# Second PSUM bank for the weighted-value sums, three rotating banks for the side tiles, and the two output-projection tiles merged into one

A Trainium2 kernel in raw Bass, reviewed for correctness before it was run.

## The reference

~~~python
import numpy as np
import jax
import jax.numpy as jnp
def _softmax(x, axis=-1):
    return jax.nn.softmax(x, axis=axis)
def _gelu(x):
    return jax.nn.gelu(x, approximate=True)
def _silu(x):
    return jax.nn.silu(x)
def _sigmoid(x):
    return jax.nn.sigmoid(x)
def _layernorm(x, axis=-1, eps=1e-05):
    m = jnp.mean(x, axis=axis, keepdims=True)
    v = jnp.var(x, axis=axis, keepdims=True)
    return (x - m) / jnp.sqrt(v + eps)
def _scatter_add(tgt, idx, src, axis=0):
    return tgt.at[idx].add(src)
def _segment_sum(src, seg, n):
    return jax.ops.segment_sum(src, seg, n)
kernel_name = 'mk_lm_tower_d1_tok_ids768_r4_59d24d'
def setup_inputs(seed: int=0):
    np.random.seed(seed)
    _w = jnp.asarray
    def _rec_inputs():
        import jax
        import jax.numpy as jnp
        _rk = jax.random.key(seed)
        x = jax.random.randint(jax.random.fold_in(_rk, 1), (8, 256), 0, 70, jnp.int32)
        return x
    x = _rec_inputs()
    def _L0_tok_setup():
        import jax, jax.numpy as jnp
        import numpy as np
        import math
        D_MODEL = 192
        BASE = D_MODEL // 3
        def positional_encoding(seq_length, d_model, dtype=jnp.float32):
            pos = jnp.arange(seq_length, dtype=dtype)[:, None]
            i_even = jnp.arange(0, d_model, 2, dtype=dtype)
            inv = jnp.exp(-(i_even / d_model) * math.log(10000.0))
            ang = pos * inv
            pe = jnp.stack([jnp.sin(ang), jnp.cos(ang)], axis=-1)
            return pe.reshape(seq_length, d_model)
        key = jax.random.key(seed)
        k_tok, k_c, k_s, k_q, k_sp = jax.random.split(key, 5)
        tokens = jax.random.randint(k_tok, (64, 512), 0, 70, dtype=jnp.int64)
        scale = 1.0
        color_W = jax.random.normal(k_c, (4, BASE), dtype=jnp.float32) * scale
        shape_W = jax.random.normal(k_s, (4, BASE), dtype=jnp.float32) * scale
        quantity_W = jax.random.normal(k_q, (4, BASE), dtype=jnp.float32) * scale
        special_W = jax.random.normal(k_sp, (6, D_MODEL), dtype=jnp.float32) * scale
        return {'tokens': tokens, 'color_W': color_W, 'shape_W': shape_W, 'quantity_W': quantity_W, 'special_W': special_W}
    _L0_tok_all = _L0_tok_setup()
    _L0_tok_in = {k: v for k, v in _L0_tok_all.items() if k in ('color_W', 'shape_W', 'quantity_W', 'special_W')}
    del _L0_tok_all
    def _L0_attn_setup():
        import jax, jax.numpy as jnp
        import numpy as np
        B, N, DIM = (16, 577, 192)
        HEADS, HEAD_DIM = (12, 64)
        QKV_DIM = HEADS * HEAD_DIM
        MAX_REL = 14
        TABLE_ROWS = 2 * MAX_REL + 2
        def _rel_indices(n, max_rel):
            m = n - 1
            side = int(m ** 0.5)
            r = np.arange(m)
            dv = r[None, :] // side - r[:, None] // side
            dh = r[None, :] % side - r[:, None] % side
            iv = np.clip(dv, -max_rel, max_rel) + max_rel + 1
            ih = np.clip(dh, -max_rel, max_rel) + max_rel + 1
            iv = np.pad(iv, ((1, 0), (1, 0)))
            ih = np.pad(ih, ((1, 0), (1, 0)))
            return (jnp.asarray(iv), jnp.asarray(ih))
        key = jax.random.key(seed)
        ks = jax.random.split(key, 8)
        return {'x': jax.random.normal(ks[0], (B, N, DIM), jnp.float32), 'qkv_w': jax.random.normal(ks[1], (3 * QKV_DIM, DIM), jnp.float32) * 0.02, 'proj_w': jax.random.normal(ks[2], (DIM, QKV_DIM), jnp.float32) * 0.02, 'proj_b': jnp.zeros((DIM,), jnp.float32), 'tab_kv': jax.random.normal(ks[3], (TABLE_ROWS, HEAD_DIM), jnp.float32) * 0.02, 'tab_kh': jax.random.normal(ks[4], (TABLE_ROWS, HEAD_DIM), jnp.float32) * 0.02, 'tab_vv': jax.random.normal(ks[5], (TABLE_ROWS, HEAD_DIM), jnp.float32) * 0.02, 'tab_vh': jax.random.normal(ks[6], (TABLE_ROWS, HEAD_DIM), jnp.float32) * 0.02}
    _L0_attn_all = _L0_attn_setup()
    _L0_attn_in = {k: v for k, v in _L0_attn_all.items() if k in ('qkv_w', 'proj_w', 'proj_b', 'tab_kv', 'tab_kh', 'tab_vv', 'tab_vh')}
    del _L0_attn_all
    def _L0_ffn_setup():
        import jax, jax.numpy as jnp
        import numpy as np
        B, S, D_IN, D_HID, D_OUT = (32, 128, 192, 768, 192)
        key = jax.random.key(seed)
        k1, k2, k3, k4 = jax.random.split(key, 4)
        init_k = float(np.sqrt(1.0 / D_IN))
        init_k2 = float(np.sqrt(1.0 / D_HID))
        x = jax.random.normal(k1, (B, S, D_IN), dtype=jnp.float32)
        in_weight = jax.random.uniform(k2, (D_HID, D_IN), dtype=jnp.float32, minval=-init_k, maxval=init_k)
        in_bias = jax.random.uniform(k3, (D_HID,), dtype=jnp.float32, minval=-init_k, maxval=init_k)
        out_weight = jax.random.uniform(k4, (D_HID, D_OUT), dtype=jnp.float32, minval=-init_k2, maxval=init_k2)
        return {'x': x, 'in_weight': in_weight, 'in_bias': in_bias, 'out_weight': out_weight}
    _L0_ffn_all = _L0_ffn_setup()
    _L0_ffn_in = {k: v for k, v in _L0_ffn_all.items() if k in ('in_weight', 'in_bias', 'out_weight')}
    del _L0_ffn_all
    return {'x': x, 'L0_tok_color_W': _L0_tok_in['color_W'], 'L0_tok_shape_W': _L0_tok_in['shape_W'], 'L0_tok_quantity_W': _L0_tok_in['quantity_W'], 'L0_tok_special_W': _L0_tok_in['special_W'], 'L0_attn_qkv_w': _L0_attn_in['qkv_w'], 'L0_attn_proj_w': _L0_attn_in['proj_w'], 'L0_attn_proj_b': _L0_attn_in['proj_b'], 'L0_attn_tab_kv': _L0_attn_in['tab_kv'], 'L0_attn_tab_kh': _L0_attn_in['tab_kh'], 'L0_attn_tab_vv': _L0_attn_in['tab_vv'], 'L0_attn_tab_vh': _L0_attn_in['tab_vh'], 'L0_ffn_in_weight': _L0_ffn_in['in_weight'], 'L0_ffn_in_bias': _L0_ffn_in['in_bias'], 'L0_ffn_out_weight': _L0_ffn_in['out_weight']}
def reference(x, L0_tok_color_W, L0_tok_shape_W, L0_tok_quantity_W, L0_tok_special_W, L0_attn_qkv_w, L0_attn_proj_w, L0_attn_proj_b, L0_attn_tab_kv, L0_attn_tab_kh, L0_attn_tab_vv, L0_attn_tab_vh, L0_ffn_in_weight, L0_ffn_in_bias, L0_ffn_out_weight):
    import jax
    import jax.numpy as jnp
    def _L0_tok_ref(tokens, color_W, shape_W, quantity_W, special_W):
        import jax, jax.numpy as jnp
        import numpy as np
        import math
        D_MODEL = 192
        BASE = D_MODEL // 3
        def positional_encoding(seq_length, d_model, dtype=jnp.float32):
            pos = jnp.arange(seq_length, dtype=dtype)[:, None]
            i_even = jnp.arange(0, d_model, 2, dtype=dtype)
            inv = jnp.exp(-(i_even / d_model) * math.log(10000.0))
            ang = pos * inv
            pe = jnp.stack([jnp.sin(ang), jnp.cos(ang)], axis=-1)
            return pe.reshape(seq_length, d_model)
        B, S = tokens.shape
        d_model = special_W.shape[1]
        t = jnp.minimum(tokens, 63)
        color = t // 16
        shape = t % 16 // 4
        quantity = t % 4
        feat_emb = jnp.concatenate([color_W[color], shape_W[shape], quantity_W[quantity]], axis=-1)
        sp_idx = jnp.clip(tokens - 64, 0, special_W.shape[0] - 1)
        spec_emb = special_W[sp_idx]
        emb = jnp.where((tokens < 64)[..., None], feat_emb, spec_emb)
        pe = positional_encoding(S, d_model, dtype=emb.dtype)
        out = emb * jnp.asarray(math.sqrt(d_model), emb.dtype) + pe[None, :, :]
        return out
    def _L0_attn_ref(x, qkv_w, proj_w, proj_b, tab_kv, tab_kh, tab_vv, tab_vh):
        import jax, jax.numpy as jnp
        import numpy as np
        B, N, DIM = (16, 577, 192)
        HEADS, HEAD_DIM = (12, 64)
        QKV_DIM = HEADS * HEAD_DIM
        MAX_REL = 14
        TABLE_ROWS = 2 * MAX_REL + 2
        def _rel_indices(n, max_rel):
            m = n - 1
            side = int(m ** 0.5)
            r = np.arange(m)
            dv = r[None, :] // side - r[:, None] // side
            dh = r[None, :] % side - r[:, None] % side
            iv = np.clip(dv, -max_rel, max_rel) + max_rel + 1
            ih = np.clip(dh, -max_rel, max_rel) + max_rel + 1
            iv = np.pad(iv, ((1, 0), (1, 0)))
            ih = np.pad(ih, ((1, 0), (1, 0)))
            return (jnp.asarray(iv), jnp.asarray(ih))
        b, n, _ = x.shape
        scale = HEAD_DIM ** (-0.5)
        qkv = (x @ qkv_w.T).reshape(b, n, 3, HEADS, HEAD_DIM).transpose(2, 0, 3, 1, 4)
        q, k, v = (qkv[0], qkv[1], qkv[2])
        attn = jnp.einsum('bhqd,bhkd->bhqk', q, k) * scale
        iv, ih = _rel_indices(n, MAX_REL)
        r_p_k = tab_kv[iv] + tab_kh[ih]
        attn = attn + jnp.einsum('bhqd,qkd->bhqk', q, r_p_k) * scale
        attn = jax.nn.softmax(attn, axis=-1)
        out = jnp.einsum('bhqk,bhkd->bhqd', attn, v)
        r_p_v = tab_vv[iv] + tab_vh[ih]
        out = out + jnp.einsum('bhqk,qkd->bhqd', attn, r_p_v)
        out = out.transpose(0, 2, 1, 3).reshape(b, n, QKV_DIM)
        return out @ proj_w.T + proj_b
    def _L0_ffn_ref(x, in_weight, in_bias, out_weight):
        import jax, jax.numpy as jnp
        import numpy as np
        B, S, D_IN, D_HID, D_OUT = (32, 128, 192, 768, 192)
        lead = x.shape[:-1]
        xt = x.reshape(-1, in_weight.shape[1])
        h = jax.nn.gelu(jnp.einsum('td,hd->th', xt, in_weight) + in_bias, approximate=False)
        out = jnp.einsum('th,ho->to', h, out_weight)
        return out.reshape(*lead, out_weight.shape[1])
    h = _L0_tok_ref(x, L0_tok_color_W, L0_tok_shape_W, L0_tok_quantity_W, L0_tok_special_W)
    h = h + _L0_attn_ref(_layernorm(h, axis=-1), L0_attn_qkv_w, L0_attn_proj_w, L0_attn_proj_b, L0_attn_tab_kv, L0_attn_tab_kh, L0_attn_tab_vv, L0_attn_tab_vh)
    h = h + _L0_ffn_ref(_layernorm(h, axis=-1), L0_ffn_in_weight, L0_ffn_in_bias, L0_ffn_out_weight)
    return h
_drawn_inputs = setup_inputs
def setup_inputs(seed=0):
    import zlib
    import numpy as np
    out = dict(_drawn_inputs(seed))
    spreads = {'L0_attn_proj_b': (0.0, 0.8)}
    factors = {'L0_attn_qkv_w': 8.0,
     'L0_attn_proj_w': 8.0,
     'L0_attn_tab_kv': 8.0,
     'L0_attn_tab_kh': 8.0,
     'L0_attn_tab_vv': 22.815,
     'L0_attn_tab_vh': 23.41,
     'L0_ffn_in_weight': 4.162,
     'L0_ffn_in_bias': 8.0,
     'L0_ffn_out_weight': 3.911}
    for name, (base, spread) in spreads.items():
        noise = np.random.default_rng([zlib.crc32(name.encode()), seed]).standard_normal(out[name].shape)
        drawn = base * np.exp(spread * noise) if base else spread * noise
        out[name] = jnp.asarray(drawn.astype(out[name].dtype))
    for name, factor in factors.items():
        out[name] = (out[name] * factor).astype(out[name].dtype)
    return out
~~~

## The kernel before

This version passed the check below.

Parts that the change does not touch are left out, as marked.

~~~python
from contextlib import ExitStack
import math
import numpy as np
import concourse.bass as bass
from concourse import mybir
F32 = mybir.dt.float32
F32R = mybir.dt.float32r
I32 = mybir.dt.int32
ALU = mybir.AluOpType
ACT = mybir.ActivationFunctionType
AX = mybir.AxisListType
B, S, D = 8, 256, 192
H, DH = 12, 64
HALF = H // 2
PAIRS = H // 2
HID = 768
DA, DB = 128, D - 128
TC = S // 128
SIDE = int((S - 1) ** 0.5)
ROWS = (S - 1) // SIDE
MAX_REL = 14
REL = ROWS + SIDE
AUG = DH + REL
NGRP = ROWS + SIDE
VOCAB = 70
EPS = 1e-5
SCALE = DH ** -0.5
RPT, CPT = 5, 5
R_TILES = [range(g, min(g + RPT, ROWS)) for g in range(0, ROWS, RPT)]
C_TILES = [range(g, g + CPT) for g in range(0, SIDE, CPT)]
RN, CN = PAIRS * SIDE, PAIRS * ROWS
NTOK = S * B
CHUNK = H * DH
def plan(with_tail, with_front):
    steps = [[] for _ in range(H)]
    def put(s, *tiles):
        steps[s] += tiles
    tail = lambda s, *tiles: put(s, *tiles) if with_tail else None
    front = lambda s, *tiles: put(s, *tiles) if with_front else None
    front(0, ("x", 0))
    tail(0, ("c0", 0))
    front(1, ("k", 0), ("k", 1))
    tail(1, ("c0", 1))
    front(2, ("k", 2), ("q", 0))
    tail(2, ("c0", 2))
    front(3, ("q", 1), ("q", 2))
    tail(3, ("r1", 0))
    front(4, ("a", 0), ("a", 1))
    tail(4, ("r1", 1), ("r1", 2))
    front(5, ("a", 2), ("a", 3))
    tail(5, ("r1", 3), ("c1", 0))
    front(6, ("b", 0), ("b", 1))
    tail(6, ("c1", 1))
    tail(7, ("c1", 2))
    front(7, ("b", 2), ("v", 0))
    tail(8, ("o", 0))
    front(8, ("v", 1))
    tail(9, ("o", 1))
    put(9, ("r0", 0))
    put(10, ("r0", 1), ("r0", 2))
    front(10, ("v", 2))
    put(11, ("r0", 3))
    front(11, ("v", 3))
    return steps
TILES = {"x": 1, "q": 3, "k": 3, "a": len(R_TILES), "b": len(C_TILES), "v": 4,
         "r0": len(R_TILES), "c0": len(C_TILES), "r1": len(R_TILES), "c1": len(C_TILES), "o": TC}
FRONT = ("x", "q", "k", "a", "b", "v")
TAIL = ("c0", "r1", "c1", "o")
FRONT_TILES = sum(TILES[k] for k in FRONT)
OWN_TILES = TILES["r0"]
MERGED = sum(TILES.values())
FRONT_DMAS = 6
G_BANKS = 4
ON_ACT = {"x", "q", "k", "a", "b", "v"}
ON_DVE = {"x", "v", "r0", "c0", "r1", "c1", "o"}
class Batch:
    def __init__(self, k, i=None):
        self.k, self.i = k, i
        self.par = k % 2
    def at(self, n, c=0):
        if self.i is None:
            return n * self.k + c
        return self.i * (2 * n) + (n * self.k + c)
    def half(self, n, c=0):
        if self.i is None:
            return n * (self.k // 2) + c
        return self.i * n + (n * (self.k // 2) + c)
    def after(self, d):
        return Batch(self.k + d, self.i)
    def exists(self, d):
        return self.i is not None or 0 <= self.k + d < B
TURN, WEIGH = 2, 3
def behind(b, s, lag, do):
    if lag <= s < H + lag:
        do(b, s - lag)
    elif s < lag and b.exists(-1):
        do(b.after(-1), H + s - lag)
def wait(eng, sem, value):
    if not isinstance(value, int) or value > 0:
        eng.wait_ge(sem, value)
def high_low(eng, low, whole, high):
    return eng.tensor_tensor(low, whole, high.bitcast(F32), ALU.subtract)
def build(nc, tok, etab, pe, qkw, proj_w, proj_b, key_rel, key_t0, val_rel, val_t0, key_hot, val_hot,
          ident_in, w1_in, b1_in, w2_in, out):
    with ExitStack() as ctx:
        def sb(name, shape, dt=F32):
            return ctx.enter_context(nc.sbuf_tensor(name, shape, dt))
        def sem(name):
            return ctx.enter_context(nc.semaphore(name))
        bank = [ctx.enter_context(nc.psum_tensor(f"bank{n}", [128, 512], F32)) for n in range(8)]
        score_bank, pt_bank, u_bank, g_bank = bank[0:2], bank[2], bank[3], bank[4:8]
        ident = sb("ident", [128, 128])
        iota_i = sb("iota_i", [128, 1], I32)
        iota_f = sb("iota_f", [128, 1])
        eps_sb = sb("eps_sb", [128, 1])
        wa_hi = sb("wa_hi", [DA, 3 * H * DH], F32R)
        wa_lo = sb("wa_lo", [DA, 3 * H * DH], F32R)
        wb_hi = sb("wb_hi", [2 * DB, 3 * H * DH], F32R)
        wb_lo = sb("wb_lo", [2 * DB, 3 * H * DH], F32R)[DB:2 * DB]
        val_sb = sb("val_sb", [3 * REL, (NGRP + 1) * DH], F32R)
        pw_sb = sb("pw_sb", [128, PAIRS, D])
        pb_sb = sb("pb_sb", [128, D])
        key_rel_sb = sb("key_rel_sb", [128, NGRP + 2, 64])
        key_t0_sb = sb("key_t0_sb", [128, 2])
        key_t0s = sb("key_t0s", [128, 1])
        val_t0_sb = sb("val_t0_sb", [1, 2, DH])
        val_t0s = sb("val_t0s", [1, DH])
        b1_sb = sb("b1_sb", [128, HID // 128])
        h_sb = sb("h_sb", [128, B * TC, D])
        stats = sb("stats", [128, B * TC, 6])
        mv = sb("mv", [128, B * TC, 2])
# ... lines 132 to 138 left out
        Q = [sb(f"Q{p}", [AUG, H, S]) for p in range(2)]
        K = [sb(f"K{p}", [128, H, S]) for p in range(2)]
# ... lines 141 to 147 left out
        P = [sb(f"P{p}", [128, TC, S]) for p in range(3)]
        PT_hi = [sb(f"PT_hi{p}", [128, TC, S], F32R) for p in range(2)]
        PT_lo = [sb(f"PT_lo{p}", [128, TC, S], F32R) for p in range(2)]
        OT = [sb(f"OT{p}", [128, PAIRS, S]) for p in range(2)]
        WT = [sb(f"WT{f}", [3 * REL, HALF, S], F32R) for f in range(2)]
# ... lines 153 to 161 left out
        w1a_dram, w1b_dram = (nc.dram_tensor(n, shape, F32, kind="Internal").ap() for n, shape in
# ... lines 163 to 223 left out
        o_sent = [sem(f"o_sent{p}") for p in range(2)]
        def in_order(b, steps, first, before):
            seq = list(before)
            out_steps = []
            for tl in steps:
                cur = []
                for kind, j in tl:
                    tb = b.after(1) if kind in FRONT else b.after(-1) if kind in TAIL else b
                    n = len(seq) - G_BANKS
                    cur.append((tb, kind, j, (first + n) % G_BANKS, seq[n]))
                    seq.append((tb, kind, j))
                out_steps.append(cur)
            return out_steps
        def tiles(b):
            if b.i is None and b.k == 0:
                first, before = FRONT_TILES, [(b, "v", j) for j in range(4)]
            else:
                first = 2 * FRONT_TILES + OWN_TILES + (b.k - 1) * MERGED
                before = [(b.after(-1), "r0", 2), (b, "v", 2), (b.after(-1), "r0", 3), (b, "v", 3)]
            return in_order(b, plan(b.exists(-1), b.exists(1)), first, before)
        first_front = [[tile for tile in tl if tile[1] in FRONT]
                       for tl in in_order(Batch(-1), [[t for t in tl if t[0] in FRONT] for tl in plan(False, True)],
                                          0, [None] * G_BANKS)]
        beside_last = [(Batch(B - 1 if kind == "r0" else B - 2), kind, j)
                       for step in plan(True, False) for kind, j in step]
        last_tail = in_order(Batch(B), [[t for t in tl if t[0] in TAIL] for tl in plan(True, False)],
                             2 * FRONT_TILES + OWN_TILES + (B - 2) * MERGED + len(beside_last),
                             beside_last[-G_BANKS:])
        whole, upper, lower = slice(0, 128), slice(0, 64), slice(64, 128)
        chunks = []
        for part in (1, 0, 2):
            cols = slice(part * CHUNK, part * CHUNK + CHUNK)
            chunks.append((qkw[0:DA, cols], [whole], wa_hi[:, cols], wa_lo[:, cols], whole))
            chunks.append((qkw[DA:D, cols], [upper, lower], wb_hi[:, cols], wb_lo[:, cols], lower))
# ... lines 258 to 260 left out
        def _(sp):
# ... lines 262 to 273 left out
            sp.dma_start(hot_sb, val_hot.rearrange("(t p) f -> p t f", p=128)).then_inc(ld_hot_v, 16)
            sp.dma_start(K[0][DH:AUG, :, :], key_hot.unsqueeze(1).to_broadcast([REL, H, S])).then_inc(ld_hot, 16)
            sp.dma_start(pb_sb[:], proj_b.partition_broadcast(128)).then_inc(ld_proj, 16)
            sp.dma_start(pw_sb[:], proj_w.rearrange("(r p) n -> p r n", p=128)).then_inc(ld_proj, 16)
            sp.dma_start(b1_sb[:], b1_in).then_inc(ld_b1, 16)
            for dst, src in ((w1a_dram, w1_in[0:DA, :]),
# ... lines 280 to 282 left out
            for n in range(3):
                sp.dma_start(val_raw[REL * n:REL * n + REL], val_rel).then_inc(ld_val, 16)
            def known(value):
                return value if isinstance(value, int) else sp.snap(value)
            def place_front(b):
                qk_used = known(b.at(H, -H))
                ready = [known(b.at(n, n)) for n in (TILES["q"], 1, TILES["a"], TILES["b"])]
                wait(sp, scores_ready, qk_used)
                for src, dst, staged, n, sent in ((k_pair, K, k_ready, ready[1], k_sent),
                                                  (q_pair, Q, moved["q"], ready[0], front_dma)):
                    sp.wait_ge(staged, n)
                    for e in range(2):
                        sp.dma_start(dst[b.par][0:DH, e::2, :], src[64 * e:64 * e + 64, :, :]).then_inc(sent, 16)
                for src, kind, r0, n, ev in ((a_stage, "a", DH, ROWS, ready[2]), (b_stage, "b", DH + ROWS, SIDE, ready[3])):
                    sp.wait_ge(moved[kind], ev)
                    for e in range(2):
                        sp.dma_start(Q[b.par][r0:r0 + n, e::2, :], src[32 * e:32 * e + n, :, :]).then_inc(front_dma, 16)
            place_front(Batch(0))
            sp.wait_ge(val_split, 2)
            sp.dma_start(K[1][DH:AUG, :, :], key_hot.unsqueeze(1).to_broadcast([REL, H, S])).then_inc(ld_hot, 16)
            for k in range(1, B):
                place_front(Batch(k))
            sp.wait_ge(scores_ready, H * (B - 1))
            sp.dma_start(w2_sb, w2_in.rearrange("(m p) n -> p m n", p=128)).then_inc(ld_w2, 16)
            sp.wait_ge(filled["v"], TILES["v"] * B)
            sp.wait_ge(in_dram, 48)
            for src, dst in ((w1a_dram, w1a_lo), (w1b_dram, w1b_lo)):
# ... lines 310 to 319 left out
        def _(pool):
            pool.iota(iota_i[:], [[0, 1]], base=0, channel_multiplier=1).then_inc(iota_done, 1)
            pool.memset(key_rel_sb[:], 0.0).then_inc(zeroed, 1)
            for n, (_, _, hi, lo, rows) in enumerate(chunks):
                pool.wait_ge(raw_hi, n + 1)
                if n > 0:
                    pool.wait_ge(raw_lo, n)
                high_low(pool, lo, raw[n][rows], hi[rows]).then_inc(raw_lo, 1)
            pool.wait_ge(raw_lo, len(chunks))
            pool.wait_ge(ld_hot_v, 16)
            for p in range(2):
                for t in range(TC):
                    pool.tensor_copy(V_hi[p][:, t, :, DH:AUG],
                                     hot_sb[:, t, :].unsqueeze(1).to_broadcast([128, H, REL])).then_inc(hot_placed, 1)
            pool.wait_ge(ld_val, 48)
            pool.tensor_copy(val_sb[:], val_raw).then_inc(val_split, 1)
            pool.wait_ge(val_split, 1)
            high_low(pool, val_sb[2 * REL:3 * REL], val_raw[2 * REL:3 * REL],
                     val_sb[2 * REL:3 * REL]).then_inc(val_split, 1)
            pool.wait_ge(val_split, 2)
            def add_bias(b):
                pool.wait_ge(hn_ready, b.at(1, 1))
                o = h_sb[:, bass.ds(b.at(TC), TC), :]
                pool.tensor_tensor(o, o, pb_sb[:].unsqueeze(1).to_broadcast([128, TC, D]),
                                   ALU.add).then_inc(bias_added, 1)
            def scale(b, h):
                pool.wait_ge(rden_ready, b.at(H, h + 1))
# ... lines 347 to 353 left out
            def split_w1(n, hi, lo):
# ... lines 355 to 357 left out
                pool.wait_ge(ffn_hi, n + 1)
                high_low(pool, lo, lo.bitcast(F32), hi).then_inc(ffn_split, 1)
            pool.wait_ge(ld_proj, 32)
            add_bias(Batch(0))
# ... lines 362 to 365 left out
            for h in range(H):
# ... lines 367 to 369 left out
                if h == 7:
                    split_w1(1, w1b_hi, w1b_lo)
        def split_x(eng, on_act, b, G, hi_sem, hi_count):
            p = b.par
            if on_act:
                eng.activation(x_hi[:], G[:, :].rearrange("p (a s) -> p a s", a=2), ACT.Copy).then_inc(hi_sem, 1)
            else:
                eng.wait_ge(hi_sem, hi_count)
                high_low(eng, x_hi[0:DB, 1, :], G[0:DB, S:2 * S], x_hi[0:DB, 1, :])
        def evacuate(eng, on_act, b, kind, j, bk):
            G = g_bank[bk]
            p = b.par
            eng.wait_ge(filled[kind], b.at(TILES[kind], j + 1))
            def copy(dst, src, scale=1.0):
                if on_act:
# ... lines 385 to 388 left out
            if kind == "x" and on_act:
                wait(eng, filled["v"], b.at(4))
            if j == 0 and kind in ("q", "k"):
                wait(eng, front_dma, b.at(16 * FRONT_DMAS))
            if j == 0 and kind == "a":
                eng.wait_ge(k_sent, b.at(32, 32))
            if j == 0 and kind == "v" and on_act:
                wait(eng, pv_done, b.at(H, -H))
            if kind in ("r0", "r1") and j == 0:
                eng.wait_ge(ot_ready, b.at(H, HALF if kind == "r0" else H))
            if kind in ("c0", "c1") and j == 0:
                rows = "r" + kind[1]
                eng.wait_ge(moved[rows], b.at(TILES[rows], TILES[rows]))
            if kind in ("q", "k"):
                dst = {"q": q_pair, "k": k_pair}[kind]
                ins = copy(dst[:, 2 * j:2 * j + 2, :], G[:, :].rearrange("p (r s) -> p r s", r=2),
                           SCALE if kind == "q" else 1.0)
            elif kind == "x":
                split_x(eng, on_act, b, G, moved_hi["x"], b.at(1, 1))
                if on_act:
                    return
                ins = high_low(eng, x_lo[:], G[:, 0:S], x_hi[:, 0, :])
            elif kind == "v":
                t, heads = j // 2, slice(6 * (j % 2), 6 * (j % 2) + 6)
                hi, whole_v = V_hi[p][:, t, heads, 0:DH], G[:, 0:6 * DH].rearrange("p (h d) -> p h d", h=6)
                if on_act:
                    if t == 0:
                        eng.wait_ge(v0_added, b.at(2, j + 1))
                    copy(hi, whole_v).then_inc(moved_hi["v"], 1)
                    return
                if t == 0:
                    v0 = whole_v[0:1]
                    eng.tensor_tensor(v0, v0, val_t0s[0:1, :].unsqueeze(1).to_broadcast([1, 6, DH]),
                                      ALU.add).then_inc(v0_added, 1)
                eng.wait_ge(moved_hi["v"], b.at(TILES["v"], j + 1))
                ins = high_low(eng, V_lo[p][:, t, heads, :], whole_v, hi)
            elif kind == "o":
                o = h_sb[:, bass.ds(b.at(TC, j), 1), :].rearrange("p t d -> p (t d)")
                ins = eng.tensor_tensor(o, G[:, 0:D], o, ALU.add)
            elif kind == "a":
                g = R_TILES[j]
                n = len(g)
                ins = copy(a_stage[:, :, 1 + SIDE * g[0]:1 + SIDE * (g[0] + n)],
                           G[0:64, 0:n * RN].rearrange("p (q r) -> p r q", r=PAIRS))
                if j == len(R_TILES) - 1:
                    c0 = n * RN
                    copy(a_stage[:, :, 0], G[0:64, c0:c0 + PAIRS])
                    ins = copy(b_stage[:, :, 0], G[0:64, c0 + PAIRS:c0 + 2 * PAIRS])
            elif kind == "b":
                g = C_TILES[j]
                ins = copy(b_stage[:, :, 1:S].rearrange("p r (a c) -> p r c a", c=SIDE)[:, :, g[0]:g[0] + CPT, :],
                           G[0:64, 0:CPT * CN].rearrange("p (c a r) -> p r c a", c=CPT, r=PAIRS))
            else:
                pair = slice(int(kind[1]) * HALF // 2, (int(kind[1]) + 1) * HALF // 2)
                for e in range(2):
                    o = OT[p][DH * e:DH * e + DH, pair, :]
                    if kind[0] == "r":
                        g = R_TILES[j]
                        n = len(g)
                        dst = o[:, :, 1 + SIDE * g[0]:1 + SIDE * (g[0] + n)]
                        src = G[0:DH, 0:n * RN].rearrange("p (q r e) -> p e r q", r=HALF // 2, e=2)[:, e]
# ... lines 450 to 454 left out
                    if kind[0] == "r" and j == len(R_TILES) - 1:
                        c0 = n * RN
                        ins = eng.tensor_tensor(o[:, :, 0], G[0:DH, c0:c0 + HALF].rearrange("p (r e) -> p e r", e=2)[:, e],
                                                o[:, :, 0], ALU.add)
            ins.then_inc(moved[kind], 1)
        @block.scalar
        def _(act):
            act.dma_start(ident[:], ident_in).then_inc(ld_emb, 16)
            def split(n):
                act.wait_ge(raw_in[n], 16 * len(chunks[n][1]))
                act.activation(chunks[n][2], raw[n], ACT.Copy).then_inc(raw_hi, 1)
            def std(r):
                act.wait_ge(mv_done, r + 1)
                act.activation(rstd[:, passes[r]], mv[:, passes[r], 1], ACT.Sqrt, bias=eps_sb[:, 0:1]).then_inc(std_done, 1)
            split(0)
            split(1)
            act.wait_ge(eps_set, 1)
            std(0)
            for n in range(2, len(chunks)):
                split(n)
            std(1)
            def exps(b, h):
                act.wait_ge(negmax_ready, b.at(H, h + 1))
                wait(act, pt_full, b.at(H, h - 2))
                for t in range(TC):
                    ins = act.activation(P[h % 3][:, t, :], score_bank[h % 2][:, t * S:t * S + S], ACT.Exp,
                                         bias=negmax[:, h % 4, t:t + 1],
                                         accum_out=den[:, h % 4, t:t + 1])
                ins.then_inc(probs_ready, 1)
            def move_pt(b, h):
                act.wait_ge(pt_full, b.at(H, h + 1))
                wait(act, pv_done, b.at(H, h - 1))
                act.activation(PT_hi[h % 2][:], pt_bank[:, :].rearrange("p (k q) -> p k q", k=TC),
                               ACT.Copy).then_inc(pt_hi_ready, 1)
            def move_ot(b, h):
                act.wait_ge(pv_done, b.at(H, h + 1))
                for r0 in (0, 2 * REL):
                    ins = act.activation(WT[h // HALF][r0:r0 + REL, h % HALF, :], u_bank[DH:AUG, 0:S], ACT.Copy)
                ins.then_inc(wt_hi_ready, 1)
                act.activation(OT[b.par][DH * (h % 2):DH * (h % 2) + DH, h // 2, :],
                               u_bank[0:DH, 0:S], ACT.Copy).then_inc(ot_ready, 1)
            def side(tl):
                for tb, kind, j, bk, _ in tl:
                    if kind in ON_ACT:
                        evacuate(act, True, tb, kind, j, bk)
            def batch(b):
                for s, tl in enumerate(tiles(b)):
                    behind(b, s, TURN, move_pt)
                    exps(b, s)
                    behind(b, s, WEIGH, move_ot)
                    side(tl)
            for tl in first_front:
                side(tl)
            act.wait_ge(hot_placed, 2 * TC)
            batch(Batch(0))
            with act.Fori(0, (B - 2) // 2) as i:
                batch(Batch(1, i))
                batch(Batch(2, i))
# ... lines 513 to 519 left out
            def high_x(b):
                act.wait_ge(fx_full, b.at(1, 1))
                wait(act, f1_full, b.at(3))
                split_x(act, True, b, bank[6], fx_hi, None)
            def gelu(b):
                wait(act, f2_full, b.at(1, -1))
                for m in range(HID // 128):
                    if m % 2 == 0:
                        act.wait_ge(f1_full, b.at(3, m // 2 + 1))
                    act.activation(gT[b.par][:, m, :], bank[3 * b.par + m // 2][:, (m % 2) * S:(m % 2) * S + S],
                                   ACT.Gelu, bias=b1_sb[:, m:m + 1]).then_inc(g_ready, 1)
# ... lines 531 to 534 left out
            behind(last, H + 2, WEIGH, move_ot)
            act.wait_ge(ld_b1, 16)
            gelu(Batch(0))
            high_x(Batch(1))
# ... lines 539 to 544 left out
        def _(dve):
# ... lines 546 to 567 left out
            def normalise(b, turned, done):
                wait(dve, turned, b.at(1))
                for t in range(TC):
                    n = bass.ds(b.at(TC, t), 1)
# ... lines 572 to 575 left out
            for c in range(B):
                dve.wait_ge(emb_full, c + 1)
                dve.scalar_tensor_tensor(out=h_sb[:, TC * c:TC * c + TC, :].rearrange("p t d -> p (t d)"),
                                         in0=bank[c][:, 0:TC * D], scalar=math.sqrt(D),
                                         in1=pe_sb.rearrange("p t d -> p (t d)"),
                                         op0=ALU.mult, op1=ALU.add).then_inc(h_ready, 1)
                dve.wait_ge(h_ready, c + 1)
                moments(Batch(c))
# ... lines 584 to 589 left out
            dve.wait_ge(ld_rel, 16 * 5)
            dve.tensor_tensor(key_t0s[:], key_t0_sb[:, 0:1], key_t0_sb[:, 1:2], ALU.add).then_inc(t0_ready, 1)
            dve.tensor_tensor(val_t0s[:], val_t0_sb[:, 0, :], val_t0_sb[:, 1, :], ALU.add).then_inc(t0_ready, 1)
            dve.wait_ge(t0_ready, 2)
            def maxima(b, h):
                dve.wait_ge(scores_ready, b.at(H, h + 1))
                dve.tensor_reduce(negmax[:, h % 4, :], score_bank[h % 2][:, :].rearrange("p (t s) -> p t s", t=TC),
                                  AX.X, ALU.max, negate=True).then_inc(negmax_ready, 1)
            def invert_sums(b, h):
                dve.wait_ge(probs_ready, b.at(H, h + 1))
                dve.reciprocal(rden[:, h % 4, :], den[:, h % 4, :]).then_inc(rden_ready, 1)
            def low_pt(b, h):
                dve.wait_ge(pt_hi_ready, b.at(H, h + 1))
                high_low(dve, PT_lo[h % 2][:], pt_bank[:, :].rearrange("p (k q) -> p k q", k=TC),
                         PT_hi[h % 2][:]).then_inc(pt_lo_ready, 1)
            def move_wt(b, h):
                dve.wait_ge(wt_hi_ready, b.at(H, h + 1))
                w = WT[h // HALF]
                high_low(dve, w[REL:2 * REL, h % HALF, :], u_bank[DH:AUG, 0:S],
                         w[2 * REL:3 * REL, h % HALF, :]).then_inc(wt_ready, 1)
            def side(tl):
                for tb, kind, j, bk, _ in tl:
                    if kind == "o" and j == 0:
                        dve.wait_ge(bias_added, tb.at(1, 1))
                    if kind in ON_DVE:
                        evacuate(dve, False, tb, kind, j, bk)
                    if kind == "o" and j == TC - 1:
                        dve.wait_ge(moved["o"], tb.at(TC, TC))
                        moments(tb)
                    if kind == "k" and j == PAIRS // 2 - 1:
                        dve.wait_ge(moved["k"], tb.at(TILES["k"], TILES["k"]))
                        dve.tensor_scalar(k_pair[:, :, 0], k_pair[:, :, 0], key_t0s[:, 0:1], None,
                                          ALU.add).then_inc(k_ready, 1)
            def batch(b):
                for s, tl in enumerate(tiles(b)):
                    maxima(b, s)
                    behind(b, s, 1, invert_sums)
                    if s == 0 and b.exists(1):
                        normalise(b.after(1), filled["x"], hn_ready)
                    behind(b, s, TURN, low_pt)
                    side(tl)
                    behind(b, s, WEIGH, move_wt)
            for tl in first_front:
# ... lines 633 to 644 left out
            def results(b):
                p = b.par
                dve.wait_ge(f2_full, b.at(1, 1))
                wait(dve, o_sent[p], b.half(16))
                dve.tensor_tensor(obuf[p], bank[7][:, 0:TC * D].rearrange("p (t d) -> p t d", t=TC),
                                  h_sb[:, bass.ds(b.at(TC), TC), :], ALU.add).then_inc(o_ready[p], 1)
            def norm_block(b):
                normalise(b, fx_full, fn_ready)
            def low_x(b):
                split_x(dve, False, b, bank[6], fx_hi, b.at(1, 1))
                high_low(dve, x_lo[:], bank[6][:, 0:S], x_hi[:, 0, :]).then_inc(fx_lo, 1)
            def block_ff(b):
                if b.exists(2):
# ... lines 658 to 680 left out
        def _(pe_):
# ... lines 682 to 706 left out
            def scores(b, h):
                if h == 0:
                    pe_.wait_ge(k_sent, b.at(32, 32))
                    pe_.wait_ge(front_dma, b.at(16 * FRONT_DMAS, 16 * FRONT_DMAS))
                wait(pe_, probs_ready, b.at(H, h - 1))
                for t in range(TC):
                    ins = mm(score_bank[h % 2][:, t * S:t * S + S], Q[b.par][:, h, t * 128:t * 128 + 128],
                             K[b.par][0:AUG, h, :], start=True, stop=True)
                ins.then_inc(scores_ready, 1)
            def turn_p(b, h):
                pe_.wait_ge(probs_scaled, b.at(H, h + 1))
                wait(pe_, pt_lo_ready, b.at(H, h))
                for k in range(TC):
                    for t in range(TC):
                        ins = pe_.transpose(pt_bank[:, k * S + t * 128:k * S + t * 128 + 128],
                                            P[h % 3][:, t, k * 128:k * 128 + 128], ident[:])
                ins.then_inc(pt_full, 1)
            def values(b, h):
                if h == 0:
                    pe_.wait_ge(moved["v"], b.at(TILES["v"], TILES["v"]))
                wait(pe_, ot_ready, b.at(H, h))
                wait(pe_, wt_ready, b.at(H, h))
                pe_.wait_ge(pt_lo_ready, b.at(H, h + 1))
                p, U = b.par, u_bank[:, 0:S]
                for k in range(TC):
                    mm(U[0:AUG], V_hi[p][:, k, h, :], PT_hi[h % 2][:, k, :], start=(k == 0), stop=False)
                    mm(U[0:DH], V_lo[p][:, k, h, :], PT_hi[h % 2][:, k, :], start=False, stop=False)
                    ins = mm(U[0:AUG], V_hi[p][:, k, h, :], PT_lo[h % 2][:, k, :], start=False, stop=(k == TC - 1))
                ins.then_inc(pv_done, 1)
            def by_query(t):
                return t[:, :, :].rearrange("p r s -> p s r")
            def rel_values(out_t, f, g, queries):
                return mm(out_t, val_sb[:, g * DH:g * DH + DH], by_query(WT[f])[:, queries, :],
                          start=True, stop=True)
            def static_first(b):
                return b.i is None and b.k == 0
            def fill(b, kind, j, bk, before):
                G = g_bank[bk]
                if before is not None:
                    b0, kind0, j0 = before
                    wait(pe_, moved[kind0], b0.at(TILES[kind0], j0 + 1))
                p = b.par
                if kind == "x":
                    pe_.wait_ge(hn_ready, b.at(1, 1))
                    ins = turn_x(G)
                elif kind in "qk":
                    if kind == "k" and j == 0:
                        pe_.wait_ge(moved["x"], b.at(1, 1))
                    if static_first(b) and j == 0:
                        pe_.wait_ge(raw_lo, 2 if kind == "k" else 4)
# ... lines 757 to 765 left out
                elif kind == "a":
                    if static_first(b) and j == 0:
                        pe_.wait_ge(ld_rel, 16 * 5)
                    if j == 0:
                        pe_.wait_ge(moved["q"], b.at(3, 3))
                    for m, g in enumerate(R_TILES[j]):
                        ins = mm(G[0:64, m * RN:m * RN + RN], key_rel_sb[:, g, :],
                                 by_query(q_pair)[:, 1 + SIDE * g:1 + SIDE * g + SIDE, :], start=True, stop=True)
                    if j == len(R_TILES) - 1:
                        for m in range(2):
                            c0 = len(R_TILES[j]) * RN + m * PAIRS
                            ins = mm(G[0:64, c0:c0 + PAIRS], key_rel_sb[:, NGRP + m, :], q_pair[:, :, 0],
                                     start=True, stop=True)
                elif kind == "b":
                    for m, g in enumerate(C_TILES[j]):
                        ins = mm(G[0:64, m * CN:m * CN + CN], key_rel_sb[:, ROWS + g, :],
                                 by_query(q_pair)[:, 1 + g:S:SIDE, :], start=True, stop=True)
                elif kind[0] == "r":
                    f = int(kind[1])
                    if j == 0:
                        pe_.wait_ge(wt_ready, b.at(H, HALF * (f + 1)))
                    for m, g in enumerate(R_TILES[j]):
                        ins = rel_values(G[0:DH, m * RN:m * RN + RN], f, g, slice(1 + SIDE * g, 1 + SIDE * g + SIDE))
                    if j == len(R_TILES) - 1:
                        c0 = len(R_TILES[j]) * RN
                        ins = rel_values(G[0:DH, c0:c0 + HALF], f, NGRP, slice(0, 1))
                elif kind[0] == "c":
                    for m, g in enumerate(C_TILES[j]):
                        ins = rel_values(G[0:DH, m * CN:m * CN + CN], int(kind[1]), ROWS + g, slice(1 + g, S, SIDE))
                elif kind == "o":
                    if j == 0:
                        pe_.wait_ge(moved["c1"], b.at(TILES["c1"], TILES["c1"]))
                    for r in range(PAIRS):
                        ins = mm(G[:, 0:D], OT[p][:, r, j * 128:j * 128 + 128], pw_sb[:, r, :],
                                 start=(r == 0), stop=(r == PAIRS - 1))
                ins.then_inc(filled[kind], 1)
            def side(tl):
                for tile in tl:
                    fill(*tile)
            def batch(b):
                for s, tl in enumerate(tiles(b)):
                    scores(b, s)
                    behind(b, s, TURN, turn_p)
                    behind(b, s, WEIGH, values)
                    side(tl)
            pe_.wait_ge(h_ready, B)
            for tl in first_front:
                side(tl)
            pe_.wait_ge(ld_hot, 16)
            pe_.wait_ge(hot_placed, 2 * TC)
# ... lines 816 to 827 left out
            def turn_block(b):
                pe_.wait_ge(fn_ready, b.at(1, 1))
                wait(pe_, fx_lo, b.at(1))
                turn_x(bank[6]).then_inc(fx_full, 1)
            def hidden(b):
                pe_.wait_ge(fx_lo, b.at(1, 1))
                wait(pe_, g_ready, b.at(6, -6))
                for m in range(HID // 128):
                    ins = project(bank[3 * b.par + m // 2][:, (m % 2) * S:(m % 2) * S + S], False,
# ... lines 837 to 839 left out
            def outputs(b):
                pe_.wait_ge(g_ready, b.at(6, 6))
                wait(pe_, o_ready[1 - b.par], b.half(1, b.par))
                for t in range(TC):
                    for m in range(HID // 128):
                        ins = mm(bank[7][:, t * D:t * D + D], gT[b.par][:, m, t * 128:t * 128 + 128], w2_sb[:, m, :],
                                 start=(m == 0), stop=(m == HID // 128 - 1))
                ins.then_inc(f2_full, 1)
            def block_ff(b):
                if b.exists(2):
                    turn_block(b.after(2))
                outputs(b)
                if b.exists(2):
                    hidden(b.after(2))
            pe_.wait_ge(moved["r0"], TILES["r0"] * B)
            turn_block(Batch(0))
            behind(last, H + 2, WEIGH, values)
            pe_.wait_ge(ffn_split, 2)
            hidden(Batch(0))
            for tl in last_tail:
                side(tl)
            pe_.wait_ge(moved["o"], TC * B - 1)
            turn_block(Batch(1))
            hidden(Batch(1))
            pe_.wait_ge(ld_w2, 16)
            pe_.wait_ge(moved["o"], TC * B)
            for p in range(2):
                block_ff(Batch(p))
            with pe_.Fori(0, B // 2 - 2) as i:
                for p in range(2):
                    block_ff(Batch(2 + p, i))
            for k in (B - 2, B - 1):
                block_ff(Batch(k))
def rel_windows(table, n):
    q, k = np.arange(n)[:, None], np.arange(n)[None, :]
    return table[np.clip(k - q, -MAX_REL, MAX_REL) + MAX_REL + 1]
def kernel(**inputs):
    import concourse.bacc as bacc
    from concourse.bass_utils import run_bass_kernel_spmd
    a = {k.split("_", 2)[-1] if k.startswith("L0_") else k: np.asarray(v) for k, v in inputs.items()}
    code = np.arange(VOCAB - a["special_W"].shape[0])
# ... lines 881 to 920 left out
    args = [nc.dram_tensor("in_" + k, v.shape, mybir.dt.from_np(v.dtype), kind="ExternalInput").ap()
            for k, v in arrays.items()]
    args.append(nc.dram_tensor("out", (B, S, D), F32, kind="ExternalOutput").ap())
# ... lines 924 to 927 left out
~~~

## The change

The accumulator of `values` gets two banks, `u_bank[h % 2]`, so that the matmuls of one head need not wait until ScalarE and VectorE have emptied the previous head's sums. The bank comes from the side-tile ring, which shrinks from four banks to three. To fit, the two halves of the output projection share one bank as a single tile `o`, with a single VectorE add into `h_sb`, and `v` tile 1 moves to step 9. The ring's starting contents, the counts on `moved["o"]` and the hand-over to the feed-forward phase follow.

~~~diff
--- before.py
+++ after.py
@@ -53,25 +53,24 @@
     tail(6, ("c1", 1))
     tail(7, ("c1", 2))
     front(7, ("b", 2), ("v", 0))
     tail(8, ("o", 0))
-    front(8, ("v", 1))
-    tail(9, ("o", 1))
     put(9, ("r0", 0))
+    front(9, ("v", 1))
     put(10, ("r0", 1), ("r0", 2))
     front(10, ("v", 2))
     put(11, ("r0", 3))
     front(11, ("v", 3))
     return steps
 TILES = {"x": 1, "q": 3, "k": 3, "a": len(R_TILES), "b": len(C_TILES), "v": 4,
-         "r0": len(R_TILES), "c0": len(C_TILES), "r1": len(R_TILES), "c1": len(C_TILES), "o": TC}
+         "r0": len(R_TILES), "c0": len(C_TILES), "r1": len(R_TILES), "c1": len(C_TILES), "o": 1}
 FRONT = ("x", "q", "k", "a", "b", "v")
 TAIL = ("c0", "r1", "c1", "o")
 FRONT_TILES = sum(TILES[k] for k in FRONT)
 OWN_TILES = TILES["r0"]
 MERGED = sum(TILES.values())
 FRONT_DMAS = 6
-G_BANKS = 4
+G_BANKS = 3
 ON_ACT = {"x", "q", "k", "a", "b", "v"}
 ON_DVE = {"x", "v", "r0", "c0", "r1", "c1", "o"}
 class Batch:
     def __init__(self, k, i=None):
@@ -107,9 +106,9 @@
             return ctx.enter_context(nc.sbuf_tensor(name, shape, dt))
         def sem(name):
             return ctx.enter_context(nc.semaphore(name))
         bank = [ctx.enter_context(nc.psum_tensor(f"bank{n}", [128, 512], F32)) for n in range(8)]
-        score_bank, pt_bank, u_bank, g_bank = bank[0:2], bank[2], bank[3], bank[4:8]
+        score_bank, pt_bank, u_bank, g_bank = bank[0:2], bank[2], bank[3:5], bank[5:8]
         ident = sb("ident", [128, 128])
         iota_i = sb("iota_i", [128, 1], I32)
         iota_f = sb("iota_f", [128, 1])
         eps_sb = sb("eps_sb", [128, 1])
@@ -235,12 +234,12 @@
                 out_steps.append(cur)
             return out_steps
         def tiles(b):
             if b.i is None and b.k == 0:
-                first, before = FRONT_TILES, [(b, "v", j) for j in range(4)]
+                first, before = FRONT_TILES, [(b, "v", j) for j in (1, 2, 3)]
             else:
                 first = 2 * FRONT_TILES + OWN_TILES + (b.k - 1) * MERGED
-                before = [(b.after(-1), "r0", 2), (b, "v", 2), (b.after(-1), "r0", 3), (b, "v", 3)]
+                before = [(b, "v", 2), (b.after(-1), "r0", 3), (b, "v", 3)]
             return in_order(b, plan(b.exists(-1), b.exists(1)), first, before)
         first_front = [[tile for tile in tl if tile[1] in FRONT]
                        for tl in in_order(Batch(-1), [[t for t in tl if t[0] in FRONT] for tl in plan(False, True)],
                                           0, [None] * G_BANKS)]
@@ -422,10 +421,10 @@
                                       ALU.add).then_inc(v0_added, 1)
                 eng.wait_ge(moved_hi["v"], b.at(TILES["v"], j + 1))
                 ins = high_low(eng, V_lo[p][:, t, heads, :], whole_v, hi)
             elif kind == "o":
-                o = h_sb[:, bass.ds(b.at(TC, j), 1), :].rearrange("p t d -> p (t d)")
-                ins = eng.tensor_tensor(o, G[:, 0:D], o, ALU.add)
+                o = h_sb[:, bass.ds(b.at(TC), TC), :]
+                ins = eng.tensor_tensor(o, G[:, 0:TC * D].rearrange("p (t d) -> p t d", t=TC), o, ALU.add)
             elif kind == "a":
                 g = R_TILES[j]
                 n = len(g)
                 ins = copy(a_stage[:, :, 1 + SIDE * g[0]:1 + SIDE * (g[0] + n)],
@@ -488,12 +487,12 @@
                                ACT.Copy).then_inc(pt_hi_ready, 1)
             def move_ot(b, h):
                 act.wait_ge(pv_done, b.at(H, h + 1))
                 for r0 in (0, 2 * REL):
-                    ins = act.activation(WT[h // HALF][r0:r0 + REL, h % HALF, :], u_bank[DH:AUG, 0:S], ACT.Copy)
+                    ins = act.activation(WT[h // HALF][r0:r0 + REL, h % HALF, :], u_bank[h % 2][DH:AUG, 0:S], ACT.Copy)
                 ins.then_inc(wt_hi_ready, 1)
                 act.activation(OT[b.par][DH * (h % 2):DH * (h % 2) + DH, h // 2, :],
-                               u_bank[0:DH, 0:S], ACT.Copy).then_inc(ot_ready, 1)
+                               u_bank[h % 2][0:DH, 0:S], ACT.Copy).then_inc(ot_ready, 1)
             def side(tl):
                 for tb, kind, j, bk, _ in tl:
                     if kind in ON_ACT:
                         evacuate(act, True, tb, kind, j, bk)
@@ -604,18 +603,18 @@
                          PT_hi[h % 2][:]).then_inc(pt_lo_ready, 1)
             def move_wt(b, h):
                 dve.wait_ge(wt_hi_ready, b.at(H, h + 1))
                 w = WT[h // HALF]
-                high_low(dve, w[REL:2 * REL, h % HALF, :], u_bank[DH:AUG, 0:S],
+                high_low(dve, w[REL:2 * REL, h % HALF, :], u_bank[h % 2][DH:AUG, 0:S],
                          w[2 * REL:3 * REL, h % HALF, :]).then_inc(wt_ready, 1)
             def side(tl):
                 for tb, kind, j, bk, _ in tl:
-                    if kind == "o" and j == 0:
+                    if kind == "o":
                         dve.wait_ge(bias_added, tb.at(1, 1))
                     if kind in ON_DVE:
                         evacuate(dve, False, tb, kind, j, bk)
-                    if kind == "o" and j == TC - 1:
-                        dve.wait_ge(moved["o"], tb.at(TC, TC))
+                    if kind == "o":
+                        dve.wait_ge(moved["o"], tb.at(1, 1))
                         moments(tb)
                     if kind == "k" and j == PAIRS // 2 - 1:
                         dve.wait_ge(moved["k"], tb.at(TILES["k"], TILES["k"]))
                         dve.tensor_scalar(k_pair[:, :, 0], k_pair[:, :, 0], key_t0s[:, 0:1], None,
@@ -723,12 +722,12 @@
                 ins.then_inc(pt_full, 1)
             def values(b, h):
                 if h == 0:
                     pe_.wait_ge(moved["v"], b.at(TILES["v"], TILES["v"]))
-                wait(pe_, ot_ready, b.at(H, h))
-                wait(pe_, wt_ready, b.at(H, h))
+                wait(pe_, ot_ready, b.at(H, h - 1))
+                wait(pe_, wt_ready, b.at(H, h - 1))
                 pe_.wait_ge(pt_lo_ready, b.at(H, h + 1))
-                p, U = b.par, u_bank[:, 0:S]
+                p, U = b.par, u_bank[h % 2][:, 0:S]
                 for k in range(TC):
                     mm(U[0:AUG], V_hi[p][:, k, h, :], PT_hi[h % 2][:, k, :], start=(k == 0), stop=False)
                     mm(U[0:DH], V_lo[p][:, k, h, :], PT_hi[h % 2][:, k, :], start=False, stop=False)
                     ins = mm(U[0:AUG], V_hi[p][:, k, h, :], PT_lo[h % 2][:, k, :], start=False, stop=(k == TC - 1))
@@ -792,13 +791,13 @@
                 elif kind[0] == "c":
                     for m, g in enumerate(C_TILES[j]):
                         ins = rel_values(G[0:DH, m * CN:m * CN + CN], int(kind[1]), ROWS + g, slice(1 + g, S, SIDE))
                 elif kind == "o":
-                    if j == 0:
-                        pe_.wait_ge(moved["c1"], b.at(TILES["c1"], TILES["c1"]))
-                    for r in range(PAIRS):
-                        ins = mm(G[:, 0:D], OT[p][:, r, j * 128:j * 128 + 128], pw_sb[:, r, :],
-                                 start=(r == 0), stop=(r == PAIRS - 1))
+                    pe_.wait_ge(moved["c1"], b.at(TILES["c1"], TILES["c1"]))
+                    for t in range(TC):
+                        for r in range(PAIRS):
+                            ins = mm(G[:, t * D:t * D + D], OT[p][:, r, t * 128:t * 128 + 128], pw_sb[:, r, :],
+                                     start=(r == 0), stop=(r == PAIRS - 1))
                 ins.then_inc(filled[kind], 1)
             def side(tl):
                 for tile in tl:
                     fill(*tile)
@@ -857,13 +856,12 @@
             pe_.wait_ge(ffn_split, 2)
             hidden(Batch(0))
             for tl in last_tail:
                 side(tl)
-            pe_.wait_ge(moved["o"], TC * B - 1)
             turn_block(Batch(1))
             hidden(Batch(1))
             pe_.wait_ge(ld_w2, 16)
-            pe_.wait_ge(moved["o"], TC * B)
+            pe_.wait_ge(moved["o"], B)
             for p in range(2):
                 block_ff(Batch(p))
             with pe_.Fori(0, B // 2 - 2) as i:
                 for p in range(2):
~~~

## The check

The check is the build for the chip, then a run in the instruction-level simulator with its race detector on. The run must end, and the outputs must be finite and agree with the reference within bounds. The ways it can end:

A. it passes
B. a data race: two accesses to the same memory (SBUF, PSUM or DRAM) that nothing orders, a PSUM bank conflict among them
C. a semaphore race: a wait that different increments can meet, or an increment or clear that is not ordered with a wait and can change what the wait sees
D. deadlock or hang: instructions wait on each other for ever, whether the build finds the cycle, the simulator stops, or the run times out
E. NaN or inf turns up in an output or on the way
F. wrong values: finite, but they differ from the reference by more than the check allows
G. a read of memory that was never written or still holds another tile's data, or an access out of bounds
H. the build refuses the kernel: no space, an operand or instruction that the hardware rules do not allow, or a check of the builder such as low-precision accumulation
I. the chip stops the program with an error

## The review, before the run

**Ring arithmetic (least trusted).** Per batch there are 18 front tiles, 4 own tiles and 3+4+3+1 = 11 tail tiles, so `MERGED` = 33.
- One loop trip covers two batches, 66 tiles, which is 0 mod 3, so the fixed bank numbers hold on every trip.
- The first fronts end with v1, v2, v3 at positions 15 to 17. This matches `for j in (1, 2, 3)` and `first` = 18.
- A later batch's plan ends r0 0, v1, r0 1, r0 2, v2, r0 3, v3. The last three match the new `before`.
- Batch 1 starts at 18+22 = 40, which equals `2 * FRONT_TILES + OWN_TILES`.

**Hand-over to the feed-forward.** `last_tail` starts at 40 + 6·33 + 15 = 253, and 253 mod 3 = 1. Its eleven tiles put c1 1 in bank 5, c1 2 in bank 6 and o in bank 7.
- `turn_block(Batch(1))` writes bank 6 with the old wait on `moved["o"]` removed. The fill of `o` has already waited `moved["c1"]` to 24, so bank 6 is empty, and `o` is in bank 7.
- `hidden(Batch(1))` writes banks 3, 4 and 5. Bank 5 is covered by the same c1 wait.
- Banks 3 and 4 are the U banks. `r1` tile 0 waits `wt_ready` to 96. VectorE's r1 move waits `ot_ready` to 96 before c1 can be moved. Both readers are therefore finished.
- `outputs` writes bank 7 after `pe_.wait_ge(moved["o"], B)`, and eight increments arrive.
- `turn_block(Batch(0))` takes bank 6 after all 32 r0 moves. `hidden(Batch(0))` waits `fx_lo` before the tail reuses bank 6.

**U double buffering.** `values(h)` reuses the bank of h−2. It waits `ot_ready` and `wt_ready` to `b.at(H, h - 1)`, which is exactly the completion of h−2. H is even, so parity carries across batches. At batch 0 the non-positive values are skipped. All three consumers index `u_bank[h % 2]`. ScalarE's second read uses partitions 0–63 and VectorE's uses 64–95, so the quadrants differ, as before.

**Orders the older wait might have supplied.**
- `WT` is rewritten only after `pv_done` of a `values` that follows c0 (or c1) in TensorE order.
- `PT_hi` waits `pv_done` of h−2, and `PT_lo` follows `PT_hi`.
- `OT` alternates by batch parity.
- `negmax`, `den`, `rden` and `P` are guarded by the `probs_ready` and `pt_full` chains.

**Deadlock.** Steps 4 and 5 carry four tiles against three banks. r1 2 waits for a0 and c1 0 waits for a2, each in its own step. ScalarE reaches them using only scores, turn and values work that TensorE issues before `side`. a0 also waits `k_sent`, which depends on step 2 only. At step 9, r0 0 waits for b2 and `wt_ready` 6, given by VectorE in step 8. v1 waits for v0, from step 7. r0 1 waits for o, from step 8. VectorE's o needs only the step 8 fill and an older `bias_added`. In the first fronts, a3 waits for a0, which needs `k_sent` and no later fill. No cycle appears.

**Merged o tile.** Two sequential accumulation groups use columns 0–191 and 192–383 of one bank. The PSUM page of the Trainium skill says a starting matmul clears written bits and leaves data, so the finished first half survives. `outputs` already uses this layout. The VectorE shapes agree at [128, 2, 192]. `filled["o"]` and `moved["o"]` count one per batch in every shown wait, and `moments` still runs once per batch, after `moved["o"]`.

**Other.** No new dtype, SBUF allocation or arithmetic is introduced, and no PSUM read precedes its fill. The remaining doubt is an elided line that still counts two o tiles per batch. That would hang, but none of the shown consumers needs such a wait.

A 88%, B 4%, C 1%, D 4%, E 0.5%, F 1.5%, G 0.5%, H 0.5%, I 0%.

Forecast: A

## The result

The version passed the check.

## Which parts matter

Each of these was run through the same check:

- the change without its part at lines 796 to 865 (from `if j == 0:`) of the kernel before: deadlocked ("DeadlockException: Deadlock detected! / simulate(): machine quiescent with 8 timeline(s) still parked — deadlock: /   core 0 I-1305: parked on SemWait { wait: SyncWait { sync_type: semaphore, id: 179, ant_name: Some("fx_full"), wait_mode: sem_ge_imm, wait_value: Some(2), wait_reg: None }, receive_overhead_ns: 4 }")

## Why

**Bank rotation.** `TILES` gives 18 front, 4 own and 11 tail tiles, so `MERGED` = 33. `first` is 18 for batch 0 and 40 for batch 1, and every later batch adds 33, a multiple of three. The fixed bank numbers in the `Fori` bodies therefore stay right on every trip. `in_order` takes the tile to wait for from `seq[n]`, three places back, so each fill, except the first three of all, whose entry is `None`, waits for the tile last held by its own bank. The new `before` lists hold the three newest tiles. A list kept at four entries, or in the wrong order, would make a fill wait for the move of a tile from another bank. Such a slip was not run.

**Two U banks.** `values` for head h writes the bank of head h−2. It first passes `wait(pe_, ot_ready, b.at(H, h - 1))` and the same wait on `wt_ready`. Both counts mean that head h−2 has been read by ScalarE and VectorE. H is 12, so `h % 2` also alternates across batches. All users shown index `u_bank[h % 2]`: `move_ot`, `move_wt` and `values`. Keeping one bank with the `h - 1` counts would let a head overwrite sums still being read. Not run.

**Buffers behind the shorter waits.** `move_pt` still waits `pv_done` to `b.at(H, h - 1)` before rewriting `PT_hi`. `WT[0]` is rewritten after `values` of head 0, which TensorE issues at step 3, after the c0 fills of steps 0 to 2. `WT[1]` is rewritten from head 6, at step 9, after c1 2 at step 7.

**Merged output tile.** The fill writes columns 0–191 and then 192–383 of one bank, one finished accumulation group after the other. A single increment of `filled["o"]` follows the last matmul. VectorE reads `G[:, 0:TC * D]` after that increment.

**Hand-over.** `last_tail` starts at position 253, so c1 1, c1 2 and o lie in banks 5, 6 and 7. The fill of o waits for all 24 c1 moves, so banks 5 and 6 are empty when `turn_block(Batch(1))` and `hidden(Batch(1))` follow it in TensorE order. Bank 7 is guarded by `pe_.wait_ge(moved["o"], B)` before the first `outputs`.

**What the part left out shows.** Without the change at lines 796 to 865, TensorE keeps `pe_.wait_ge(moved["o"], TC * B - 1)`, a wait for 15. There is now one o tile per batch, so eight batches give 8 increments. In TensorE's order that wait stands before `turn_block(Batch(1))`, which gives the second increment of `fx_full`. By these counts TensorE is the holder: `moved["o"]` never gets past 8. The printed timeline is parked on `fx_full` with `wait_value: Some(2)`. That fits ScalarE's `high_x(Batch(1))`; the message does not name the engine. So the retirement of the old counts is needed.

The same part also holds the fill of the second half. Without it VectorE would add stale columns 192–383. The run stopped before any output could be compared, so this is a reading, not a result.

**Not settled.** The other orders rest on the one passing run and on reading. No run removed the `h - 1` waits, the `before` lists or the move of v1 to step 9. Nothing shown measures whether the shorter waits gain time.

## On a chip

The pass does not show whether the second U bank saves time on a chip; nothing shown bears on that. That the second group of the merged tile leaves the first half's data alone rests on the Trainium skill's PSUM page, which reports as measured that a starting matmul clears the written bits of the bank's touched quadrants and not the data.

## The review in hindsight

The forecast was right. The step that decided it was the hand-over: placing c1 1, c1 2 and o in banks 5, 6 and 7 from position 253, and seeing that the fill of o already waits for every c1 move. Together with its argument for the U banks 3 and 4, that justified dropping the old wait before `turn_block(Batch(1))`.

The review also counted "eight increments arrive" for `pe_.wait_ge(moved["o"], B)`. The pass bears this out, since that wait was met. The run with that part left out fits it too: a timeline is left parked on `fx_full`, as it would be with the old wait for 15 unmet.

Its remaining doubt, "an elided line that still counts two o tiles per batch", named the right kind of slip. In the finished change it did not occur, and the wait for 15, a shown line of that kind, was among the lines the change removes. The review could have said outright that this old wait would hang if it were kept; it treated the removal only as a question of bank safety.

## What to carry to other kernels

When several tiles are merged into one, list every wait on their semaphores and recount the increments, including the waits in the code that runs after the main loop. A count left over from the old tiling may never be reached, or may be reached at another point than was meant. If the kernel hangs, the report may name a different semaphore further down the chain, as `fx_full` did here. When a wait is dropped, find each bank and buffer it guarded and name the remaining wait that covers each.
